# A change to a kernel

A Trainium2 kernel in raw Bass. Each change is traced through the code before it is run; then its result is given, and at the end why.

## The kernel

This version passes the check below. Parts that the changes do not touch are left out, as marked.

~~~python
from contextlib import ExitStack
import concourse.bass as bass
from concourse import mybir
def transformer_block(
    nc: bass.Bass,
    x: bass.AP,
    Wq: bass.AP,
    Wk: bass.AP,
    Wv: bass.AP,
    Wo: bass.AP,
    bo: bass.AP,
    rel_pos_bias: bass.AP,
    Wfc_s: bass.AP,
    bfc_s: bass.AP,
    Wproj_s: bass.AP,
    bproj_s: bass.AP,
    Wr: bass.AP,
    Wfc: bass.AP,
    bfc: bass.AP,
    Wproj: bass.AP,
    bproj: bass.AP,
    out: bass.AP,
):
# ... lines 24 to 28 left out
    P = 128
    B, T, D = x.shape
    H, R = rel_pos_bias.shape
    HD = Wq.shape[1]
# ... lines 33 to 38 stand in the diff
    NC = QB // CH
    E = Wr.shape[1]
    NE = E + 1
    HID = Wfc_s.shape[1]
    HB = HID // P
    NCH = NB // CH
# ... lines 45 to 47 left out
    assert (P, D, R, DH, B, NC) == (128, 128, 128, 64, 2, 2)
# ... lines 49 to 52 left out
    G_UNIT = sum(GROUPS)
    G_HEAD = B * G_UNIT
    def group_of(s, g):
        return (s // QB) * G_UNIT + sum(GROUPS[: s % QB]) + g
# ... lines 57 to 63 stand in the diff
        for _c, _pv in enumerate((PV0, PV1)):
            for _s in sorted(set(_pv)):
                PV_SLOT[QB * _b + _s] = (_b, _c, _pv.index(_s), len(_pv) - _pv[::-1].index(_s))
            WO_SLOT[QB * _b + WO[_c]] = (_b, _c)
# ... lines 68 to 71 left out
             + [(n, c) for n in (1, 2) for c in range(NC, NCH)] + [(3, c) for c in range(NCH)])
    norms_to = lambda n, c: NORMS.index((n, c)) + 1
    SHARED_USE = sorted([(s, "qk", n, b, half) for s, (n, b, half) in QK_SLOT.items()]
                        + [(s % S, "wo", -(s // S), b, c) for s, (b, c) in WO_SLOT.items()])
# ... lines 76 to 81 stand in the diff
        def sb(name, shape, dt=f32):
            return ctx.enter_context(nc.sbuf_tensor(name, shape, dt))
        def pb(name, shape):
            return ctx.enter_context(nc.psum_tensor(name, shape, f32))
        def sem(name):
            return ctx.enter_context(nc.semaphore(name))
        x_sb = sb("x_sb", [P, NB, D])
        normed = sb("normed", [P, NB, D])
        acc = sb("acc", [P, NB, D])
        nT_hi = sb("nT_hi", [P, B * T], f32r)
        nT_lo = sb("nT_lo", [P, B * T], f32r)
        wqk = sb("wqk", [P, H, 2 * DH])
# ... lines 94 to 96 left out
        wo = sb("wo", [P, H, D])
        rel = sb("rel", [H, R])
        bias_line = sb("bias_line", [H, 3 * P])
        bias_all = sb("bias_all", [P, H, 2 * P])
        bias_b = [sb(f"bias_{b}", [P, 2 * P]) for b in range(B)]
        q_hl = [sb(f"q_hl{b}", [P, T], f32r) for b in range(B)]
        k_hl = [sb(f"k_hl{b}", [P, 2, T], f32r) for b in range(B)]
        v_raw = [sb(f"v_raw{b}", [P, QB, DH]) for b in range(B)]
        v_hl = [sb(f"v_hl{b}", [P, QB, 2 * DH], f32r) for b in range(B)]
        probs = [sb(f"probs{r}", [P, T]) for r in range(4)]
        pT_hi = [sb(f"pT_hi{c}", [P, CH * (c + 1), W], f32r) for c in range(NC)]
        pT_lo = [sb(f"pT_lo{c}", [P, CH * (c + 1), W], f32r) for c in range(NC)]
        oT = [sb(f"oT{c}", [P, W]) for c in range(NC)]
        head_out = [sb(f"head_out{c}", [P, W]) for c in range(NC)]
# ... lines 111 to 114 left out
        ident = sb("ident", [P, P])
        exchange = sb("exchange", [P, P])
        stats = sb("stats", [P, NB, 6])
        mv = sb("mv", [P, NB, 2])
        var_eps = sb("var_eps", [P, NB])
        std = sb("std", [P, NB])
        newton = sb("newton", [P, NB])
        rstd = sb("rstd", [P, NB])
        wv_hi = pT_hi[1][:, 0:2, :].rearrange("p a b -> p (a b)")
        wv_lo = pT_lo[1][:, 0:2, :].rearrange("p a b -> p (a b)")
# ... lines 125 to 146 stand in the diff
        out_ps = pb("out_ps", [P, W])
        shared_ps = pb("shared_ps", [P, W])
        banks = [score_ps[:, r * W:(r + 1) * W] for r in range(4)]
        def scores_of(i):
            return score_ps[:, i * W:(i + 1) * W] if i < CH else score_ps[:, (i % 2) * T:(i % 2 + 1) * T]
# ... lines 152 to 154 left out
        act_passed = sem("act_passed")
        dve_passed = sem("dve_passed")
        pool_passed = sem("pool_passed")
        x_loaded = [sem(f"x_loaded{c}") for c in range(NCH)]
        wqk_loaded = sem("wqk_loaded")
        wv_loaded = sem("wv_loaded")
# ... lines 161 to 167 stand in the diff
        bias_turned = sem("bias_turned")
        ident_ready = sem("ident_ready")
        pool_done = sem("pool_done")
# ... lines 171 to 210 left out
        moe_w_loaded = [sem(f"moe_w_loaded{i}") for i in range(2)]
# ... lines 212 to 214 left out
        logit_psum = sem("logit_psum")
        exp_ready = sem("exp_ready")
        logit_ready = sem("logit_ready")
# ... lines 218 to 231 stand in the diff
        x_blocks = x.rearrange("b (t p) d -> p (b t) d", p=P)
        out_blocks = out.rearrange("b (t p) d -> p (b t) d", p=P)
        @block.sync
        def _(sp):
            for c in range(NCH):
                sp.dma_start(x_sb[:, CH * c:CH * (c + 1), :],
                             x_blocks[:, CH * c:CH * (c + 1), :]).then_inc(x_loaded[c], 16)
            sp.wait_ge(dve_done, 2)
            sp.dma_start(bias_dram, bias_line[:]).then_inc(bias_line_stored, 16)
            sp.wait_ge(bias_line_stored, 16)
            sp.dma_start(bias_all[:], bass.AP(bias_dram.tensor, 0, [[1, P], [3 * P, H], [1, 2 * P]]))\
              .then_inc(bias_loaded, 16)
            for r in range(2):
                sp.dma_start(wo[r * DH:(r + 1) * DH, :, :],
                             Wo.rearrange("(h d) n -> d h n", h=H)).then_inc(wo_loaded, 16)
            def store_v(t):
                sp.wait_ge(v_evac_act, t + 1)
                sp.wait_ge(v_evac_dve, t + 1)
                sp.dma_start(v_dram[t * P:(t + 1) * P, :], probs[t % 4][:]).then_inc(v_stored[t % 4], 16)
            def load_v(h, b):
                src = bass.AP(v_dram.tensor, h * DH + b * T * HD, [[HD, P], [P * HD, QB], [1, DH]])
                sp.dma_start(v_raw[b][:], src).then_inc(v_loaded[b], 16)
            def place_qk(h, b):
                sp.wait_ge(qk_lo, h * (2 * B) + 2 * b + 2)
                for part in range(2):
                    sp.dma_start(q_hl[b][part * DH:(part + 1) * DH, :].bitcast(f32),
                                 k_hl[b][0:DH, part, :].bitcast(f32)).then_inc(q_copied[b], 16)
                sp.wait_ge(q_copied[b], h * 32 + 32)
                sp.dma_start(k_hl[b][0:DH, :, :].bitcast(f32), k_hl[b][DH:P, :, :].bitcast(f32))\
                  .then_inc(k_copied[b], 16)
            def head(h, last=False):
                if not (isinstance(h, int) and h == 0):
                    sp.wait_ge(v_ready, h * B)
                load_v(h, 1)
                place_qk(h, 1)
                if not last:
                    sp.wait_ge(v_ready, h * B + 1)
# ... lines 269 to 271 left out
            for t in range(NB):
                store_v(t)
            for r in range(4):
                sp.wait_ge(v_stored[r], 16 * (NB // 4))
            load_v(0, 0)
            head(0)
            with sp.Fori(1, H - 1) as h:
                head(h)
# ... lines 280 to 298 stand in the diff
                             normed[:, CH * c:CH * (c + 1), :]).then_inc(result_stored, 16)
            sp.wait_ge(result_stored, 16 * NCH)
        @block.gpsimd
        def _(pool):
            own = [0]
            def then_wait(ins):
                own[0] += 1
                ins.then_inc(pool_done, 1)
                pool.wait_ge(pool_done, own[0])
            then_wait(pool.memset(ident[:], 0.0))
            pool.affine_select(out=ident[:], in_=ident[:], compare_op=ALU.not_equal, fill=1.0, base=0,
                               pattern=[[-1, P]], channel_multiplier=1).then_inc(ident_ready, 1)
            then_wait(pool.memset(exchange[:], 0.0))
            pool.affine_select(out=exchange[:], in_=exchange[:], compare_op=ALU.not_equal, fill=1.0,
                               base=1 - P, pattern=[[1, P]], channel_multiplier=1).then_inc(ident_ready, 1)
            def split_wqk(h):
                pool.sem_inc(pool_passed, 1)
                pool.tensor_copy(wqk_hi[:], wqk[:, h, :]).then_inc(wqk_hi_done, 1)
                pool.wait_ge(wqk_hi_done, h + 1)
                pool.sem_inc(pool_passed, 1)
                pool.tensor_tensor(wqk_lo[:], wqk[:, h, :], wqk_hi[:], ALU.subtract).then_inc(wqk_ready, 1)
            def take_bias(h, b):
                pool.sem_inc(pool_passed, 1)
                pool.tensor_copy(bias_b[b][:], bias_all[:, h, :]).then_inc(bias_ready, 1)
            def zero_pads():
                for c in range(NC):
                    for part in (pT_hi, pT_lo):
                        zero = part[c][:, CH * c + CH - 1, (CH - 2) * P:(CH - 1) * P]
                        pool.tensor_scalar(zero, ident[:], 0.0, None, ALU.mult).then_inc(zeros_ready, 1)
            def split_v(h, b):
                n = h * B + b
                pool.wait_ge(v_loaded[b], h * 16 + 16)
                pool.sem_inc(pool_passed, 1)
                pool.tensor_copy(v_hl[b][:, :, 0:DH], v_raw[b][:]).then_inc(v_hi_done, 1)
                pool.wait_ge(v_hi_done, n + 1)
                pool.tensor_tensor(v_hl[b][:, :, DH:2 * DH], v_raw[b][:], v_hl[b][:, :, 0:DH],
                                   ALU.subtract).then_inc(v_ready, 1)
            def add_head(h, b, c):
                n = h * (B * NC) + b * NC + c
                pool.wait_ge(wo_scaled, n + 1)
                if not (isinstance(n, int) and n == 0):
                    pool.wait_ge(acc_added, n)
                blocks = slice(QB * b + CH * c, QB * b + CH * (c + 1))
                pool.tensor_tensor(acc[:, blocks, :], acc[:, blocks, :],
                                   head_out[c][:].rearrange("p (t d) -> p t d", d=D), ALU.add)\
# ... lines 344 to 368 left out
            split_wqk(0)
            pool.wait_ge(wv_hi_done, 1)
            pool.tensor_tensor(wv_lo, wv[:], wv_hi, ALU.subtract).then_inc(wv_split, 1)
# ... lines 372 to 386 stand in the diff
            split_v(0, 0)
            for s in range(S):
                slot(0, s, False, False)
            with pool.Fori(1, H - 1) as h:
                for s in range(S):
                    slot(h, s, True, False)
            for s in range(S):
# ... lines 394 to 404 stand in the diff
                if s in WO_SLOT:
                    if WO_SLOT[s] == (B - 1, NC - 1):
# ... lines 407 to 420 stand in the diff
            act.dma_start(wqk[:, :, 0:DH], Wq.rearrange("p (h d) -> p h d", h=H)).then_inc(wqk_loaded, 16)
            act.dma_start(wqk[:, :, DH:2 * DH], Wk.rearrange("p (h d) -> p h d", h=H)).then_inc(wqk_loaded, 16)
            act.dma_start(wv[:], Wv).then_inc(wv_loaded, 16)
# ... lines 424 to 427 left out
            def nT_evac(n, c):
                act.wait_ge(nT_psum, n * NCH + c + 1)
                act.activation(nT_hi[:, c * W:(c + 1) * W], trans_ps[c % 2][:], ACT.Copy)\
                   .then_inc(nT_hi_ready, 1)
            def split_qk_hi(h, b, half):
                act.wait_ge(qk_psum, h * (2 * B) + 2 * b + half + 1)
                if not (isinstance(h, int) and h == 0):
                    act.wait_ge(scores_ready, h * S + QB * b + QB - S)
                act.activation(k_hl[b][:, 0, half * W:(half + 1) * W], shared_ps[:], ACT.Copy).then_inc(qk_hi, 1)
# ... lines 437 to 439 left out
            act.activation(wqk[:, :, 0:DH], wqk[:, :, 0:DH], ACT.Copy, scale=SCALE).then_inc(wqk_scaled, 1)
# ... lines 441 to 443 left out
            act.activation(wv_hi, wv[:], ACT.Copy).then_inc(wv_hi_done, 1)
# ... lines 445 to 450 left out
            bias_flat = bias_all[:].rearrange("p h c -> p (h c)")
            for t in range(NB):
# ... lines 453 to 455 left out
                act.activation(probs[t % 4][:, 0:W], banks[(2 * t) % 4], ACT.Copy).then_inc(v_evac_act, 1)
                n = t - (NB - N_TURN)
                if n >= 0:
                    act.wait_ge(bias_turn_psum, n + 1)
                    act.activation(bias_flat[:, n * W:(n + 1) * W], trans_ps[n % 2][:], ACT.Copy)\
                       .then_inc(bias_turned, 1)
            for r in range(4):
                act.wait_ge(v_stored[r], 16 * (NB // 4))
            def exp(h, s):
                n = P * (s % QB + 1)
                act.wait_ge(min_ready, h * S + s + 1)
                act.activation(probs[s % 4][:, 0:n], scores_of(s % QB)[:, 0:n], ACT.Exp,
                               bias=row_min[:, s:s + 1], scale=-1.0,
                               accum_out=row_sum[:, s:s + 1]).then_inc(probs_ready, 1)
            def split_hi(h, s):
# ... lines 471 to 473 left out
                if q == 0 and not (isinstance(u, int) and u < NC):
                    act.wait_ge(oT_psum, u - (NC - 1))
                for g in range(GROUPS[i]):
# ... lines 477 to 479 left out
                    act.activation(pT_hi[c][:, CH * g:CH * g + m, q * P:(q + 1) * P],
                                   trans_ps[k % 2][:, 0:m * P].rearrange("p (m q) -> p m q", q=P),
                                   ACT.Copy).then_inc(pT_hi_ready, 1)
            def copy_oT(h, b, c, j0, j1):
# ... lines 484 to 486 left out
                act.activation(oT[c][:], out_ps[:], ACT.Copy).then_inc(oT_ready, 1)
            def slot(h, s, carried, last):
                if s >= LAG_ACT:
                    split_hi(h, s - LAG_ACT)
                elif carried:
# ... lines 492 to 503 left out
            with act.Fori(1, H - 1) as h:
# ... lines 505 to 517 left out
            root(2, 1)
            for c in range(NC):
                nT_evac(1, c)
# ... lines 521 to 550 stand in the diff
        def _(dve):
            own = [0]
            def then_wait(ins):
                own[0] += 1
                ins.then_inc(dve_done, 1)
                dve.wait_ge(dve_done, own[0])
            dve.memset(bias_line[:, 0:P], 0.0)
            then_wait(dve.memset(bias_line[:, 2 * P:3 * P], MASKED))
# ... lines 559 to 568 stand in the diff
                then_wait(last)
                dve.tensor_scalar(var_eps[:, lo:hi], mv[:, lo:hi, 1], EPS, None, ALU.add).then_inc(var_ready, 1)
            def inverse_std(n, c):
                lo, hi = CH * c, CH * (c + 1)
                r, v, t = rstd[:, lo:hi], var_eps[:, lo:hi], newton[:, lo:hi]
                dve.wait_ge(std_ready, norms_to(n, c))
                then_wait(dve.reciprocal(r, std[:, lo:hi]))
                then_wait(dve.tensor_tensor(t, r, r, ALU.mult))
# ... lines 577 to 585 stand in the diff
                dve.wait_ge(nT_hi_ready, n * NCH + c + 1)
                dve.tensor_tensor(nT_lo[:, c * W:(c + 1) * W], trans_ps[c % 2][:],
                                  nT_hi[:, c * W:(c + 1) * W], ALU.subtract).then_inc(nT_ready, 1)
            def split_qk_lo(h, b, half):
                cols = slice(half * W, (half + 1) * W)
                dve.wait_ge(qk_hi, h * (2 * B) + 2 * b + half + 1)
                dve.tensor_tensor(k_hl[b][:, 1, cols], shared_ps[:], k_hl[b][:, 0, cols],
                                  ALU.subtract).then_inc(qk_lo, 1)
            for c in range(NCH):
                dve.wait_ge(x_loaded[c], 16)
                moments(x_sb, c)
            for c in range(NCH):
                inverse_std(0, c)
                normalise(normed, x_sb, c).then_inc(normed_ready, 1)
# ... lines 600 to 604 left out
            for t in range(NB):
# ... lines 606 to 608 left out
                dve.tensor_copy(probs[t % 4][:, W:2 * W], banks[(2 * t + 1) % 4]).then_inc(v_evac_dve, 1)
            def row_minimum(h, s):
# ... lines 611 to 622 left out
                dve.sem_inc(dve_passed, 1)
                dve.tensor_tensor_reduce(out=ps[:, n - near:n], in0=ps[:, n - near:n],
                                         in1=bias_b[b][:, 2 * P - near:2 * P], scale=1.0, scalar=start,
                                         op0=ALU.add, op1=ALU.min,
                                         accum_out=row_min[:, s:s + 1]).then_inc(min_ready, 1)
            def split_lo(h, s):
                b, i = divmod(s, QB)
                c, q = divmod(i, CH)
                for g in range(GROUPS[i]):
                    k = group_of(s, g)
                    m = min(CH, i + 1 - CH * g)
                    dst = (slice(None), slice(CH * g, CH * g + m), slice(q * P, (q + 1) * P))
                    dve.wait_ge(pT_hi_ready, h * G_HEAD + k + 1)
                    dve.tensor_tensor(pT_lo[c][dst], trans_ps[k % 2][:, 0:m * P].rearrange("p (m q) -> p m q", q=P),
                                      pT_hi[c][dst], ALU.subtract).then_inc(pT_ready, 1)
# ... lines 638 to 643 left out
            def scale_head(h, b, c):
# ... lines 645 to 647 left out
                if not (isinstance(n, int) and n < NC):
                    dve.wait_ge(acc_added, n - (NC - 1))
                blocks = slice(QB * b + CH * c, QB * b + CH * (c + 1))
                dve.tensor_tensor(head_out[c][:].rearrange("p (t d) -> p t d", d=D),
                                  shared_ps[:].rearrange("p (t d) -> p t d", d=D),
                                  row_inv[:, blocks].unsqueeze(2).broadcast_to([P, CH, D]),
                                  ALU.mult).then_inc(wo_scaled, 1)
            def slot(h, s, carried, last):
# ... lines 656 to 658 left out
                elif carried:
# ... lines 660 to 671 left out
            with dve.Fori(1, H - 1) as h:
# ... lines 673 to 676 left out
            def norm_chunks(chunks):
                for c in chunks:
                    moments(acc, c)
                for c in chunks:
                    lo, hi = CH * c, CH * (c + 1)
                    inverse_std(1, c)
                    dve.tensor_tensor(shift[:, lo:hi], mv[:, lo:hi, 0], rstd[:, lo:hi], ALU.mult)
                    for t in range(lo, hi):
                        last = dve.scalar_tensor_tensor(out=x_sb[:, t, :], in0=acc[:, t, :],
                                                        scalar=rstd[:, t:t + 1], in1=x_sb[:, t, :],
                                                        op0=ALU.mult, op1=ALU.add)
                    then_wait(last)
                    moments(x_sb, c)
                for c in chunks:
                    inverse_std(2, c)
                    normalise(normed, x_sb, c).then_inc(normed_ready, 1)
# ... lines 693 to 701 left out
                    norm_chunks([0])
            norm_chunks([1])
            for c in range(NC):
# ... lines 705 to 738 stand in the diff
            dve.wait_ge(logit_psum, 1)
            lps = out_ps[:, 0:NB * E].rearrange("p (t e) -> p t e", e=E)
            each = lambda a: a.unsqueeze(2).broadcast_to([P, NB, E])
            then_wait(dve.tensor_reduce(top[0][:], lps, AX, ALU.max))
            dve.tensor_tensor(logit[:], lps, each(top[0][:]), ALU.subtract).then_inc(logit_ready, 1)
            dve.wait_ge(exp_ready, 1)
            prefer = order[:].unsqueeze(1).broadcast_to([P, NB, E])
            for i in range(2):
                then_wait(dve.tensor_reduce(top[i][:], rank[:], AX, ALU.max))
                then_wait(dve.tensor_tensor(pick[i][:], rank[:], each(top[i][:]), ALU.is_equal))
                then_wait(dve.tensor_tensor(pick[i][:], pick[i][:], prefer, ALU.mult))
                then_wait(dve.tensor_reduce(first[:], pick[i][:], AX, ALU.max))
                then_wait(dve.tensor_tensor(pick[i][:], pick[i][:], each(first[:]), ALU.is_equal))
                if i == 0:
                    then_wait(dve.scalar_tensor_tensor(
                        out=rank[:].rearrange("p t e -> p (t e)"), in0=pick[0][:].rearrange("p t e -> p (t e)"),
                        scalar=-2.0, in1=rank[:].rearrange("p t e -> p (t e)"), op0=ALU.mult, op1=ALU.add))
            then_wait(dve.tensor_tensor(first[:], top[0][:], top[1][:], ALU.add))
            then_wait(dve.reciprocal(first[:], first[:]))
# ... lines 758 to 788 stand in the diff
        def _(pe):
            def three(dst, w_hi, w_lo, m_hi, m_lo, start=True, stop=True):
                pe.matmul(dst, w_hi, m_hi, start=start, stop=False)
                pe.matmul(dst, w_hi, m_lo, start=False, stop=False)
                return pe.matmul(dst, w_lo, m_hi, start=False, stop=stop)
            def transposes(n, c):
# ... lines 795 to 797 left out
                for j in range(CH):
                    last = pe.transpose(trans_ps[c % 2][:, j * P:(j + 1) * P], normed[:, CH * c + j, :], ident[:])
                last.then_inc(nT_psum, 1)
            def project_qk(h, b, half):
                pe.wait_ge(wqk_ready, h + 1)
                cols = slice(b * T + half * W, b * T + (half + 1) * W)
                three(shared_ps[:], wqk_hi[:], wqk_lo[:], nT_hi[:, cols], nT_lo[:, cols]).then_inc(qk_psum, 1)
# ... lines 805 to 812 left out
            bias_flat = bias_all[:].rearrange("p h c -> p (h c)")
            pe.wait_ge(wv_split, 1)
            for t in range(NB):
                if t % CH == 0:
                    pe.wait_ge(nT_ready, t // CH + 1)
                for half in range(2):
                    if t >= 2:
                        pe.wait_ge(v_evac_act if half == 0 else v_evac_dve, t - 1)
                    cols, rows = slice(half * W, (half + 1) * W), slice(t * P, (t + 1) * P)
                    three(banks[(2 * t + half) % 4], nT_hi[:, rows], nT_lo[:, rows],
                          wv_hi[:, cols], wv_lo[:, cols]).then_inc(v_psum, 1)
                n = t - (NB - N_TURN)
                if n >= 0:
# ... lines 826 to 831 left out
                    pe.matmul(trans_ps[n % 2][:], exchange[:], bias_flat[:, n * W:(n + 1) * W],
                              start=True, stop=True).then_inc(bias_turn_psum, 1)
            def wait_shared(h, s, last):
                uses = [u for u in SHARED_USE if u[0] < s and not (isinstance(h, int) and h == 0 and u[2] < 0)
                        and not (last and u[2] > 0)]
                if isinstance(h, int) and h == 0 and not uses:
                    pe.wait_ge(qk_lo, NC)
                    return
                _, kind, n, b, part = uses[-1] if uses else SHARED_USE[-1]
                n = h + n if uses else h - 1
                if kind == "qk":
# ... lines 843 to 845 left out
            def scores(h, s):
# ... lines 847 to 849 left out
                if not (isinstance(h, int) and h == 0 and s < CH):
# ... lines 851 to 889 left out
            def project_out(h, b, c, j0, j1):
                if j0 == 0:
                    pe.wait_ge(oT_ready, h * (B * NC) + b * NC + c + 1)
                for j in range(j0, j1):
                    last = pe.matmul(shared_ps[:, j * P:(j + 1) * P], oT[c][:, j * P:(j + 1) * P],
# ... lines 895 to 897 left out
            def fillers(h, s, last):
                first = isinstance(h, int) and h == 0
                pieces = []
                for n, at in ((h - 1, s + S), (h, s)):
                    if at >= S and first:
# ... lines 903 to 926 left out
            for r in range(2):
                pe.wait_ge((v_evac_act, v_evac_dve)[r], NB)
# ... lines 929 to 931 left out
            with pe.Fori(1, H - 1) as h:
# ... lines 933 to 946 left out
            def logits():
                pe.wait_ge(wr_ready, 1)
                pe.wait_ge(nT_ready, 2 * NCH)
                for t in range(NB):
                    rows = slice(t * P, (t + 1) * P)
                    last = three(out_ps[:, t * E:(t + 1) * E], nT_hi[:, rows], nT_lo[:, rows], wr_hi[:], wr_lo[:])
                last.then_inc(logit_psum, 1)
            def hidden_units(e, c, i):
                for k in range(HB):
                    if not (isinstance(e, int) and e == 0 and c == 0):
                        pe.wait_ge(hidden_ready, e * (NCH * HB) + (c - 1) * HB + k + 1)
                    ws, ts = slice(k * P, (k + 1) * P), slice(c * W, (c + 1) * W)
# ... lines 959 to 972 stand in the diff
                for c in range(NCH):
                    hidden_units(e, c, i)
                    if c:
                        second_layer(e, c - 1, i)
                    else:
                        second_layer(before, NCH - 1, 1 - i)
# ... lines 979 to 998 stand in the diff
                hidden_units(0, c, 0)
# ... lines 1000 to 1020 stand in the diff
def kernel(**inputs):
    import numpy as _np
    import concourse.bacc as _bacc
# ... lines 1024 to 1027 left out
    for name in _INS:
        a = _np.ascontiguousarray(inputs[name])
        arrays[f"in_{name}"] = a
        args.append(nc.dram_tensor(f"in_{name}", a.shape, _mybir.dt.from_np(a.dtype), kind="ExternalInput").ap())
    shape = inputs["L0_attn_x"].shape
    args.append(nc.dram_tensor("out_0", shape, _mybir.dt.float32, kind="ExternalOutput").ap())
# ... lines 1034 to 1036 left out
~~~

## The check

Each version is built for the chip and then run in the instruction-level simulator with its race detector on. The run must end, and the outputs must be finite and agree with the reference within bounds. A version can fail by a data race, a semaphore race, a deadlock, NaN or inf, wrong values, a read of memory that it has not written, or a refusal by the build. The simulator fills memory that was never written with NaN and refuses most reads of bytes that still belong to an earlier tile.

## Change 1, to the kernel above

~~~diff
--- before.py
+++ after.py
@@ -33,6 +33,7 @@
     DH = HD // H
     NB = B * T // P
     QB = T // P
+    HI_BY_ACT = 2
     S = B * QB
     CH = 4
     W = CH * P
@@ -57,7 +58,7 @@
     PV_SLOT = {}
     WO_SLOT = {}
     PV0 = [7, 8, 9, 9]
-    PV1 = [10, 11, 12, 12, 12, 13, 13, 13]
+    PV1 = [11, 11, 11, 11, 13, 13, 13, 13]
     WO = [11, 15]
     QK = [0, 1]
     for _b in range(B):
@@ -76,6 +77,7 @@
     assert len({u[0] for u in SHARED_USE}) == len(SHARED_USE)
     N_TURN = H * 2 * P // W
     v_dram = nc.dram_tensor("v_scratch", (B * T, HD), f32, kind="Internal").ap()
+    gate_dram = nc.dram_tensor("gate_scratch", (E, B * T), f32, kind="Internal").ap()
     bias_dram = nc.dram_tensor("bias_scratch", (H, 3 * P), f32, kind="Internal").ap()
     ctx = ExitStack()
     with ctx:
@@ -125,22 +127,29 @@
         wfc_raw = [sb(f"wfc_raw{i}", [P, HID]) for i in range(2)]
         wfc_hi = [pT_hi[0][:, i, :] for i in range(2)]
         wfc_lo = [pT_lo[0][:, i, :] for i in range(2)]
-        wproj = [sb(f"wproj{i}", [P, HB, D]) for i in range(2)]
-        bfc_rows = sb("bfc_rows", [NE * HB, P])
-        bfc_cols = sb("bfc_cols", [P, NE * HB])
-        hidden = [[probs[2 * i + j] for j in range(2)] for i in range(2)]
+        wproj_raw = [sb(f"wproj_raw{i}", [P, HB, D]) for i in range(2)]
+        wproj_hi = [pT_hi[0][:, 2 + i, :].rearrange("p (k d) -> p k d", d=D) for i in range(2)]
+        wproj_lo = [pT_lo[0][:, 2 + i, :].rearrange("p (k d) -> p k d", d=D) for i in range(2)]
+        layer_bias = sb("layer_bias", [NE * HB + NE, P])
+        layer_bias_T = sb("layer_bias_T", [P, NE * HB + NE])
+        hidden = [[probs[2 * i + k // 2][:, (k % 2) * W:(k % 2 + 1) * W] for k in range(HB)] for i in range(2)]
+        hidden_hi = [[pT_hi[1][:, HB * i + k, :] for k in range(HB)] for i in range(2)]
+        hidden_lo = [[pT_lo[1][:, HB * i + k, :] for k in range(HB)] for i in range(2)]
         wr = sb("wr", [P, E])
         wr_hi = sb("wr_hi", [P, E], f32r)
         wr_lo = sb("wr_lo", [P, E], f32r)
-        bproj_blocks = sb("bproj_blocks", [CH * NE, W])
         logit = sb("logit", [P, NB, E])
         rank = sb("rank", [P, NB, E])
         pick = [sb(f"pick{i}", [P, NB, E]) for i in range(2)]
         order = sb("order", [P, E])
         top = [sb(f"top{i}", [P, NB]) for i in range(2)]
         first = sb("first", [P, NB])
-        gate = sb("gate", [P, NB, NE])
-        gate_T = wqk[0:CH * NE, 0:CH, :]
+        gate = sb("gate", [P, NB, E])
+        gate_T = wqk[0:CH * E, 0:CH, :]
+        gate_rows = [bias_all[:, i * (B * T // (2 * P)):(i + 1) * (B * T // (2 * P)), :].rearrange("p h c -> p (h c)")
+                     for i in range(2)]
+        gated = [head_out[c] for c in range(2)]
+        acc_T = acc[:].rearrange("p t d -> p (t d)")
         shift = sb("shift", [P, NB])
         score_ps = pb("score_ps", [P, 2 * T])
         trans_ps = [pb(f"trans_ps{r}", [P, W]) for r in range(2)]
@@ -161,7 +170,6 @@
         wo_loaded = sem("wo_loaded")
         rel_loaded = sem("rel_loaded")
         small_loaded = sem("small_loaded")
-        blocks_zeroed = sem("blocks_zeroed")
         bias_line_stored = sem("bias_line_stored")
         bias_loaded = sem("bias_loaded")
         bias_turn_psum = sem("bias_turn_psum")
@@ -218,14 +226,21 @@
         gate_ready = sem("gate_ready")
         gate_T_psum = sem("gate_T_psum")
         gate_T_ready = sem("gate_T_ready")
-        bias_added = sem("bias_added")
-        bias_psum = sem("bias_psum")
-        bfc_T_psum = sem("bfc_T_psum")
-        bfc_ready = sem("bfc_ready")
+        layer_bias_psum = sem("layer_bias_psum")
+        layer_bias_ready = sem("layer_bias_ready")
         fc_psum = sem("fc_psum")
+        wproj_hi_done = sem("wproj_hi_done")
+        wproj_ready = sem("wproj_ready")
         hidden_ready = sem("hidden_ready")
+        hidden_hi_act = sem("hidden_hi_act")
+        hidden_hi_dve = sem("hidden_hi_dve")
+        hidden_lo_ready = sem("hidden_lo_ready")
         moe_psum = sem("moe_psum")
+        gated_ready = sem("gated_ready")
         moe_added = sem("moe_added")
+        gates_stored = sem("gates_stored")
+        gates_loaded = [sem(f"gates_loaded{i}") for i in range(2)]
+        moe_out_psum = sem("moe_out_psum")
         result_ready = sem("result_ready")
         result_stored = sem("result_stored")
         block = ctx.enter_context(nc.Block())
@@ -280,19 +295,32 @@
             head(H - 1, last=True)
             def load_expert(i, wf, wp):
                 sp.dma_start(wfc_raw[i][:], wf).then_inc(moe_w_loaded[i], 16)
-                sp.dma_start(wproj[i][:], wp).then_inc(moe_w_loaded[i], 16)
+                sp.dma_start(wproj_raw[i][:], wp).then_inc(moe_w_loaded[i], 16)
             load_expert(0, Wfc_s, Wproj_s.rearrange("(k p) n -> p k n", p=P))
             load_expert(1, Wfc[0, :, :], Wproj[0, :, :].rearrange("(k p) n -> p k n", p=P))
             def expert_src(e):
                 return (bass.AP(Wfc.tensor, (e - 1) * (D * HID), [[HID, P], [1, HID]]),
                         bass.AP(Wproj.tensor, (e - 1) * (D * HID), [[D, P], [P * D, HB], [1, D]]))
             def reload(e, i):
-                sp.wait_ge(moe_psum, (e - 1) * NCH)
+                sp.wait_ge(wproj_ready, e - 1)
                 load_expert(i, *expert_src(e))
-            with sp.Fori(2, NE - 1, 2) as e:
-                reload(e, 0)
-                reload(e + 1, 1)
-            reload(NE - 1, 0)
+            def load_gates(e, i):
+                if not (isinstance(e, int) and e <= 2):
+                    sp.wait_ge(gated_ready, (e - 1) * NCH)
+                sp.dma_start(gate_rows[i], bass.AP(gate_dram.tensor, (e - 1) * (B * T), [[0, P], [1, B * T]]))\
+                  .then_inc(gates_loaded[i], 16)
+            reload(2, 0)
+            sp.wait_ge(gate_T_ready, 1)
+            for j in range(CH):
+                sp.dma_start(bass.AP(gate_dram.tensor, j * P, [[B * T, E], [W, NCH], [1, P]]),
+                             gate_T[j * E:(j + 1) * E, :, :]).then_inc(gates_stored, 16)
+            sp.wait_ge(gates_stored, 16 * CH)
+            load_gates(1, 1)
+            load_gates(2, 0)
+            with sp.Fori(3, NE - 1, 2) as e:
+                for i in range(2):
+                    reload(e + i, 1 - i)
+                    load_gates(e + i, 1 - i)
             for c in range(NCH):
                 sp.wait_ge(result_ready, c + 1)
                 sp.dma_start(out_blocks[:, CH * c:CH * (c + 1), :],
@@ -372,15 +400,12 @@
             zero_pads()
             pool.dma_start(acc[:], bass.AP(bo.tensor, 0, [[0, P], [0, NB], [1, D]])).then_inc(acc_started, 16)
             pool.dma_start(wr[:], Wr).then_inc(small_loaded, 16)
-            pool.dma_start(bfc_rows[0:HB, :], bfc_s.rearrange("(k p) -> k p", p=P)).then_inc(small_loaded, 16)
-            pool.dma_start(bfc_rows[HB:NE * HB, :], bfc.rearrange("e (k p) -> (e k) p", p=P)).then_inc(small_loaded, 16)
-            pool.memset(bproj_blocks[:], 0.0).then_inc(blocks_zeroed, 1)
-            pool.wait_ge(blocks_zeroed, 1)
-            for j in range(CH):
-                row, cols = j * NE, slice(j * D, (j + 1) * D)
-                pool.dma_start(bproj_blocks[row:row + 1, cols],
-                               bproj_s.rearrange("(a n) -> a n", a=1)).then_inc(small_loaded, 16)
-                pool.dma_start(bproj_blocks[row + 1:row + NE, cols], bproj).then_inc(small_loaded, 16)
+            for first_row, biases in ((0, bfc_s.rearrange("(k p) -> k p", p=P)),
+                                      (HB, bfc.rearrange("e (k p) -> (e k) p", p=P)),
+                                      (NE * HB, bproj_s.rearrange("(a n) -> a n", a=1)),
+                                      (NE * HB + 1, bproj)):
+                pool.dma_start(layer_bias[first_row:first_row + biases.shape[0], :], biases)\
+                    .then_inc(small_loaded, 16)
             pool.wait_ge(bias_turned, N_TURN)
             take_bias(0, 0)
             pool.wait_ge(acc_started, 16)
@@ -394,11 +419,33 @@
                 slot(H - 1, s, True, True)
             def split_wfc(e, i):
                 pool.wait_ge(moe_w_loaded[i], (e - i) * 16 + 32)
+                if not (isinstance(e, int) and e < 2):
+                    pool.wait_ge(fc_psum, (e - 1) * (NCH * HB))
                 pool.sem_inc(pool_passed, 1)
                 pool.tensor_copy(wfc_hi[i], wfc_raw[i][:]).then_inc(wfc_hi_done, 1)
                 pool.wait_ge(wfc_hi_done, e + 1)
                 pool.tensor_tensor(wfc_lo[i], wfc_raw[i][:], wfc_hi[i], ALU.subtract).then_inc(wfc_ready, 1)
-            pool.wait_ge(small_loaded, 16 * (3 + 2 * CH))
+            def split_wproj(e, i):
+                if not (isinstance(e, int) and e < 2):
+                    pool.wait_ge(moe_psum, (e - 1) * NCH)
+                pool.sem_inc(pool_passed, 1)
+                pool.tensor_copy(wproj_hi[i], wproj_raw[i][:]).then_inc(wproj_hi_done, 1)
+                pool.wait_ge(wproj_hi_done, e + 1)
+                pool.tensor_tensor(wproj_lo[i], wproj_raw[i][:], wproj_hi[i], ALU.subtract).then_inc(wproj_ready, 1)
+            def add_expert(e, c):
+                pool.wait_ge(gated_ready, e * NCH + c + 1)
+                if not (isinstance(e, int) and e == 1):
+                    pool.wait_ge(moe_added, (e - 2) * NCH + c + 1)
+                cols = slice(c * W, (c + 1) * W)
+                pool.sem_inc(pool_passed, 1)
+                pool.tensor_tensor(acc_T[:, cols], acc_T[:, cols], gated[c % 2][:], ALU.add).then_inc(moe_added, 1)
+            def expert(e, i):
+                split_wfc(e + 1, i)
+                add_expert(e, 0)
+                split_wproj(e + 1, i)
+                for c in range(1, NCH):
+                    add_expert(e, c)
+            pool.wait_ge(small_loaded, 16 * 5)
             then_wait(pool.tensor_copy(wr_hi[:], wr[:]))
             pool.tensor_tensor(wr_lo[:], wr[:], wr_hi[:], ALU.subtract).then_inc(wr_ready, 1)
             for s in range(S, TAIL):
@@ -407,14 +454,15 @@
                         pool.wait_ge(oT_psum, H * B * NC - 1)
                         split_wfc(0, 0)
                     add_head(H - 1, *WO_SLOT[s])
+            split_wproj(0, 0)
             split_wfc(1, 1)
-            def resplit(e, i):
-                pool.wait_ge(fc_psum, (e - 1) * (NCH * HB))
-                split_wfc(e, i)
-            with pool.Fori(2, NE - 1, 2) as e:
-                resplit(e, 0)
-                resplit(e + 1, 1)
-            resplit(NE - 1, 0)
+            split_wproj(1, 1)
+            expert(1, 0)
+            with pool.Fori(2, NE - 2, 2) as e:
+                expert(e, 1)
+                expert(e + 1, 0)
+            for c in range(NCH):
+                add_expert(NE - 1, c)
         @block.scalar
         def _(act):
             act.dma_start(rel[:], rel_pos_bias).then_inc(rel_loaded, 16)
@@ -521,30 +569,36 @@
             for n in (1, 2):
                 for c in range(NC, NCH):
                     root(n, c)
-            def gelu(e, c, i):
-                for k in range(HB):
-                    act.wait_ge(fc_psum, e * (NCH * HB) + c * HB + k + 1)
+            def hidden_units(e, c):
+                def high(k):
+                    act.wait_ge(hidden_ready, e * (NCH * HB) + c * HB + k + 1)
                     if k == 0 and not (isinstance(e, int) and e == 0 and c < 2):
                         act.wait_ge(moe_psum, e * NCH + c - 1)
                     act.sem_inc(act_passed, 1)
-                    act.activation(hidden[c % 2][k // 2][:, (k % 2) * W:(k % 2 + 1) * W], banks[k],
-                                   ACT.Gelu_apprx_tanh, bias=bfc_cols[:, bass.ds(e * HB + k, 1)]).then_inc(hidden_ready, 1)
-            act.wait_ge(bfc_T_psum, 1)
-            act.activation(bfc_cols[:], shared_ps[:, 0:NE * HB], ACT.Copy).then_inc(bfc_ready, 1)
-            act.wait_ge(bfc_ready, 1)
-            gelu(0, 0, 0)
-            gelu(0, 1, 0)
+                    act.activation(hidden_hi[c % 2][k], hidden[c % 2][k], ACT.Copy).then_inc(hidden_hi_act, 1)
+                for k in range(HB):
+                    act.wait_ge(fc_psum, e * (NCH * HB) + c * HB + k + 1)
+                    if not (isinstance(e, int) and e == 0 and c < 2):
+                        act.wait_ge(hidden_lo_ready, e * (NCH * HB) + (c - 2) * HB + k + 1)
+                    act.sem_inc(act_passed, 1)
+                    act.activation(hidden[c % 2][k], banks[k], ACT.Gelu_apprx_tanh,
+                                   bias=layer_bias_T[:, bass.ds(e * HB + k, 1)]).then_inc(hidden_ready, 1)
+                    if 0 < k <= HI_BY_ACT:
+                        high(k - 1)
+            act.wait_ge(layer_bias_psum, 1)
+            act.activation(layer_bias_T[:], shared_ps[:, 0:NE * HB + NE], ACT.Copy).then_inc(layer_bias_ready, 1)
+            act.wait_ge(layer_bias_ready, 1)
+            hidden_units(0, 0)
+            hidden_units(0, 1)
             for c in range(NC, NCH):
                 nT_evac(1, c)
             act.wait_ge(logit_ready, 1)
             act.activation(rank[:], logit[:], ACT.Exp).then_inc(exp_ready, 1)
-            gelu(0, 2, 0)
-            gelu(0, 3, 0)
-            with act.Fori(1, NE - 1, 2) as e:
+            hidden_units(0, 2)
+            hidden_units(0, 3)
+            with act.Fori(1, NE) as e:
                 for c in range(NCH):
-                    gelu(e, c, 1)
-                for c in range(NCH):
-                    gelu(e + 1, c, 0)
+                    hidden_units(e, c)
             for c in range(NCH):
                 root(3, c)
         @block.vector
@@ -559,10 +613,10 @@
             dve.wait_ge(rel_loaded, 16)
             then_wait(dve.tensor_scalar(bias_line[:, P:2 * P], rel[:], rel[:, 0:1], SCALE,
                                         ALU.subtract, ALU.mult))
-            def moments(src, c):
+            def moments(src, c, first=0):
                 lo, hi = CH * c, CH * (c + 1)
                 for t in range(lo, hi):
-                    last = dve.bn_stats(stats[:, t, :], src[:, t, :])
+                    last = dve.bn_stats(stats[:, t, :], src[:, t - first, :])
                 then_wait(last)
                 for t in range(lo, hi):
                     last = dve.bn_aggr(mv[:, t, :], stats[:, t, :])
@@ -577,9 +631,9 @@
                 then_wait(dve.tensor_tensor(t, t, v, ALU.mult))
                 then_wait(dve.tensor_scalar(t, t, -0.5, 1.5, ALU.mult, ALU.add))
                 then_wait(dve.tensor_tensor(r, r, t, ALU.mult))
-            def normalise(dst, src, c):
+            def normalise(dst, src, c, first=0):
                 for t in range(CH * c, CH * (c + 1)):
-                    last = dve.tensor_scalar(dst[:, t, :], src[:, t, :], mv[:, t, 0:1], rstd[:, t:t + 1],
+                    last = dve.tensor_scalar(dst[:, t, :], src[:, t - first, :], mv[:, t, 0:1], rstd[:, t:t + 1],
                                              ALU.subtract, ALU.mult)
                 return last
             def nT_evac(n, c):
@@ -705,34 +759,41 @@
                 nT_evac(1, c)
             dve.wait_ge(acc_added, H * B * NC)
             norm_chunks(range(NC, NCH))
+            def split_hidden(e, c):
+                for k in range(HB):
+                    raw, hi, lo = (a[c % 2][k] for a in (hidden, hidden_hi, hidden_lo))
+                    if k == 0 and not (isinstance(e, int) and e == 0 and c < 2):
+                        dve.wait_ge(moe_psum, e * NCH + c - 1)
+                    if k < HI_BY_ACT:
+                        dve.wait_ge(hidden_hi_act, (e * NCH + c) * HI_BY_ACT + k + 1)
+                    else:
+                        dve.wait_ge(hidden_ready, e * (NCH * HB) + c * HB + k + 1)
+                        dve.sem_inc(dve_passed, 1)
+                        dve.tensor_copy(hi, raw).then_inc(hidden_hi_dve, 1)
+                        dve.wait_ge(hidden_hi_dve, (e * NCH + c) * (HB - HI_BY_ACT) + k - HI_BY_ACT + 1)
+                    dve.sem_inc(dve_passed, 1)
+                    dve.tensor_tensor(lo, raw, hi, ALU.subtract).then_inc(hidden_lo_ready, 1)
+            def gate_expert(e, c, i):
+                cols = slice(c * W, (c + 1) * W)
+                bias = layer_bias_T[:, bass.ds(NE * HB + e, 1)]
+                dve.wait_ge(moe_psum, e * NCH + c + 1)
+                if isinstance(e, int) and e == 0:
+                    dve.tensor_scalar(acc_T[:, cols], trans_ps[c % 2][:], bias, None, ALU.add)\
+                       .then_inc(gated_ready, 1)
+                    return
+                if c == 0:
+                    dve.wait_ge(gates_loaded[i], (e + i) * 8)
+                if not (isinstance(e, int) and e == 1 and c < 2):
+                    dve.wait_ge(moe_added, (e - 1) * NCH + c - 1)
+                dve.sem_inc(dve_passed, 1)
+                dve.scalar_tensor_tensor(out=gated[c % 2][:], in0=trans_ps[c % 2][:], scalar=bias,
+                                         in1=gate_rows[i][:, cols], op0=ALU.add, op1=ALU.mult)\
+                   .then_inc(gated_ready, 1)
+            dve.wait_ge(layer_bias_ready, 1)
+            split_hidden(0, 0)
             for c in range(NC, NCH):
                 nT_evac(1, c)
-            def add_expert(e, c):
-                dve.wait_ge(moe_psum, e * NCH + c + 1)
-                if not (isinstance(e, int) and e == 0):
-                    dve.wait_ge(moe_added, e * NCH + c - NCH + 1)
-                elif c == NCH - 1:
-                    dve.wait_ge(bias_added, NCH)
-                for j in range(CH):
-                    t = CH * c + j
-                    product = trans_ps[c % 2][:, j * P:(j + 1) * P]
-                    if isinstance(e, int) and e == 0 and c < NCH - 1:
-                        last = dve.tensor_copy(acc[:, t, :], product)
-                    else:
-                        last = dve.scalar_tensor_tensor(out=acc[:, t, :], in0=product,
-                                                        scalar=gate[:, t, bass.ds(e, 1)], in1=acc[:, t, :],
-                                                        op0=ALU.mult, op1=ALU.add)
-                last.then_inc(moe_added, 1)
-            def add_biases(c):
-                dve.wait_ge(bias_psum, c + 1)
-                product = (shared_ps, out_ps)[c % 2][:].rearrange("p (t d) -> p t d", d=D)
-                blocks = acc[:, CH * c:CH * (c + 1), :]
-                if c < NCH - 1:
-                    dve.wait_ge(moe_added, c + 1)
-                    dve.tensor_tensor(blocks, blocks, product, ALU.add).then_inc(bias_added, 1)
-                else:
-                    dve.tensor_copy(blocks, product).then_inc(bias_added, 1)
-            add_expert(0, 0)
+            split_hidden(0, 1)
             for k in range(E):
                 last = dve.memset(order[:, k:k + 1], float(E - k))
             then_wait(last)
@@ -758,31 +819,37 @@
             for i in range(2):
                 then_wait(dve.tensor_tensor(top[i][:], top[i][:], first[:], ALU.mult))
                 then_wait(dve.tensor_tensor(pick[i][:], pick[i][:], each(top[i][:]), ALU.mult))
-            then_wait(dve.memset(gate[:, :, 0:1], 1.0))
-            dve.tensor_tensor(gate[:, :, 1:NE], pick[0][:], pick[1][:], ALU.add).then_inc(gate_ready, 1)
-            add_expert(0, 1)
+            dve.tensor_tensor(gate[:], pick[0][:], pick[1][:], ALU.add).then_inc(gate_ready, 1)
+            gate_expert(0, 0, 0)
+            split_hidden(0, 2)
+            gate_expert(0, 1, 0)
             dve.wait_ge(gate_T_psum, 1)
-            dve.tensor_copy(gate_T, out_ps[0:CH * NE, :].rearrange("p (c q) -> p c q", q=P))\
+            dve.tensor_copy(gate_T, out_ps[0:CH * E, :].rearrange("p (c q) -> p c q", q=P))\
                .then_inc(gate_T_ready, 1)
-            add_biases(0)
-            add_biases(1)
-            add_expert(0, 2)
-            add_biases(2)
-            add_biases(3)
+            split_hidden(0, 3)
+            gate_expert(0, 2, 0)
             for t in range(NB):
                 dve.tensor_scalar(x_sb[:, t, :], x_sb[:, t, :], shift[:, t:t + 1], None, ALU.subtract)
-            add_expert(0, 3)
-            dve.wait_ge(bias_added, NCH)
-            with dve.Fori(1, NE - 1) as e:
+            def expert(e, i, before):
                 for c in range(NCH):
-                    add_expert(e, c)
+                    split_hidden(e, c)
+                    if c:
+                        gate_expert(e, c - 1, i)
+                    else:
+                        gate_expert(before, NCH - 1, 1 - i)
+            expert(1, 1, 0)
+            with dve.Fori(2, NE - 2, 2) as e:
+                expert(e, 0, e - 1)
+                expert(e + 1, 1, e)
+            expert(NE - 1, 0, NE - 2)
+            gate_expert(NE - 1, NCH - 1, 0)
             for c in range(NCH):
-                add_expert(NE - 1, c)
-                dve.wait_ge(moe_added, (NE - 1) * NCH + c + 1)
-                moments(acc, c)
+                blocks = slice(CH * c, CH * (c + 1))
+                moe_out = banks[c].rearrange("p (t d) -> p t d", d=D)
+                dve.wait_ge(moe_out_psum, c + 1)
+                moments(moe_out, c, CH * c)
                 inverse_std(3, c)
-                then_wait(normalise(normed, acc, c))
-                blocks = slice(CH * c, CH * (c + 1))
+                then_wait(normalise(normed, moe_out, c, CH * c))
                 dve.tensor_tensor(normed[:, blocks, :], normed[:, blocks, :], x_sb[:, blocks, :], ALU.add)\
                    .then_inc(result_ready, 1)
         @block.tensor
@@ -959,14 +1026,14 @@
                     three(banks[k], wfc_hi[i][:, ws], wfc_lo[i][:, ws], nT_hi[:, ts], nT_lo[:, ts])\
                         .then_inc(fc_psum, 1)
             def second_layer(e, c, i):
-                pe.wait_ge(hidden_ready, e * (NCH * HB) + c * HB + HB)
+                pe.wait_ge(hidden_lo_ready, e * (NCH * HB) + c * HB + HB)
+                if c == 0:
+                    pe.wait_ge(wproj_ready, e + 1)
                 if not (isinstance(e, int) and e == 0 and c < 2):
-                    pe.wait_ge(moe_added, e * NCH + c - 1)
-                for j in range(CH):
-                    for k in range(HB):
-                        o = (k % 2) * W + j * P
-                        last = pe.matmul(trans_ps[c % 2][:, j * P:(j + 1) * P], hidden[c % 2][k // 2][:, o:o + P],
-                                         wproj[i][:, k, :], start=k == 0, stop=k == HB - 1)
+                    pe.wait_ge(gated_ready, e * NCH + c - 1)
+                for k in range(HB):
+                    last = three(trans_ps[c % 2][:], wproj_hi[i][:, k, :], wproj_lo[i][:, k, :],
+                                 hidden_hi[c % 2][k], hidden_lo[c % 2][k], start=k == 0, stop=k == HB - 1)
                 last.then_inc(moe_psum, 1)
             def expert(e, i, before):
                 pe.wait_ge(wfc_ready, e + 1)
@@ -979,20 +1046,15 @@
             def transpose_gates():
                 pe.wait_ge(gate_ready, 1)
                 for c in range(NCH):
-                    last = pe.transpose(out_ps[0:CH * NE, c * P:(c + 1) * P],
+                    last = pe.transpose(out_ps[0:CH * E, c * P:(c + 1) * P],
                                         gate[:, CH * c:CH * (c + 1), :].rearrange("p j e -> p (j e)"), ident[:])
                 last.then_inc(gate_T_psum, 1)
-            def gated_biases(c):
-                pe.wait_ge(gate_T_ready, 1)
-                if c >= 2:
-                    pe.wait_ge(bias_added, c - 1)
-                pe.matmul((shared_ps, out_ps)[c % 2][:], gate_T[:, c, :], bproj_blocks[:],
-                          start=True, stop=True).then_inc(bias_psum, 1)
             for c in range(NC):
                 transposes(1, c)
             pe.wait_ge(wo_scaled, H * B * NC)
-            pe.wait_ge(small_loaded, 16 * (3 + 2 * CH))
-            pe.transpose(shared_ps[:, 0:NE * HB], bfc_rows[:], ident[0:NE * HB, 0:NE * HB]).then_inc(bfc_T_psum, 1)
+            pe.wait_ge(small_loaded, 16 * 5)
+            rows = NE * HB + NE
+            pe.transpose(shared_ps[:, 0:rows], layer_bias[:], ident[0:rows, 0:rows]).then_inc(layer_bias_psum, 1)
             pe.wait_ge(wfc_ready, 1)
             for c in range(NC):
                 pe.wait_ge(nT_ready, NCH + c + 1)
@@ -1000,21 +1062,23 @@
             for c in range(NC, NCH):
                 transposes(1, c)
             pe.wait_ge(nT_ready, 2 * NCH)
+            logits()
             second_layer(0, 0, 0)
-            logits()
             hidden_units(0, 2, 0)
             second_layer(0, 1, 0)
+            hidden_units(0, 3, 0)
             transpose_gates()
-            hidden_units(0, 3, 0)
-            gated_biases(0)
-            gated_biases(1)
             second_layer(0, 2, 0)
-            gated_biases(2)
-            gated_biases(3)
             with pe.Fori(1, NE - 1, 2) as e:
                 expert(e, 1, e - 1)
                 expert(e + 1, 0, e)
             second_layer(NE - 1, NCH - 1, 0)
+            for c in range(NCH):
+                pe.wait_ge(moe_added, (NE - 2) * NCH + c + 1)
+                for j in range(CH):
+                    t = CH * c + j
+                    last = pe.transpose(banks[c][:, j * P:(j + 1) * P], acc_T[:, t * P:(t + 1) * P], ident[:])
+                last.then_inc(moe_out_psum, 1)
 _INS = ["L0_attn_x", "L0_attn_Wq", "L0_attn_Wk", "L0_attn_Wv", "L0_attn_Wo", "L0_attn_bo",
         "L0_attn_rel_pos_bias", "L0_ffn_Wfc_s", "L0_ffn_bfc_s", "L0_ffn_Wproj_s", "L0_ffn_bproj_s",
         "L0_ffn_Wr", "L0_ffn_Wfc", "L0_ffn_bfc", "L0_ffn_Wproj", "L0_ffn_bproj"]
~~~

### Trace

**Step 1. Hunks in order.**
- `HI_BY_ACT = 2`; `PV1` becomes `[11]*4 + [13]*4`.
- `gate_dram` (E, B*T) is added in DRAM.
- Buffers: `wproj_raw`; `wproj_hi/lo` in `pT_hi/lo[0]` rows 2 and 3; `layer_bias`, `layer_bias_T`; `hidden` split per k; `hidden_hi/lo` in `pT_hi/lo[1]`; `gate` loses a column; `gate_rows` in `bias_all`; `gated` is `head_out`; `acc_T` views `acc`. `bproj_blocks` is removed.
- Semaphores: the bias ones are replaced; new ones cover wproj, hidden hi/lo, gated, gates and moe_out.
- SP: `reload` waits on `wproj_ready`; gate rows are stored and broadcast.
- Pool: four bias loads, `split_wproj`, `add_expert`, new loop.
- ACT: gelu plus `high`. DVE: `split_hidden`, `gate_expert`, final norm from PSUM.
- PE: `second_layer` gives the transposed product; `logits` moves earlier; final transposes go into `banks`.

**Step 2. Sizes.** The assert gives P=D=128, DH=64, QB=8, T=1024, NB=16, NCH=4, W=512. `hidden` over four `probs` tiles of 1024 columns makes HB=4. V is evacuated as 1024 columns, so HD=1024 and H=16. E is not printed; the PE loop `Fori(1, NE - 1, 2)` in pairs needs E even. With E=8, NE=9: `layer_bias` is [45,128], `gate_T` is [32,4,128], and `gate_rows[i]` is heads 8i..8i+7, exactly 2048 columns. `pT_hi[0]` has 4 rows (0,1 wfc; 2,3 wproj); `pT_hi[1]` has 8 rows, filled by 4i+k. SBUF shrinks, since the 2 KiB `bproj_blocks` goes.

**Step 3. PV1.** `PV_SLOT` now has pieces (0,4) at 11 and (4,8) at 13. Are blocks 2 and 3 now early, at 11 instead of 12? They belong to the first transpose group (blocks 0..3), which block 0 already needed at slot 10. Blocks 4..7 move no earlier, and the last piece stays at 13. The PV wait lines are left out.

**Step 4. Mathematics and layout.** `three(trans_ps, wproj_hi[:,k,:], ..., hidden_hi, ...)` gives Wproj^T·hidden, [D, tokens], with start only at k=0. The layer-bias column `NE*HB + e` is per D partition: row 36 holds `bproj_s` and 37 onward `bproj`, matching the loads. `(product + bias) * gate_rows` is right. For the gates, `gate_T` row j*E+e, chunk c, column q goes to e*2048 + c*512 + j*128 + q, which is token (4c+j)*128+q. The final transposes turn `acc_T` block t into [token, D], and `src[:, t - first, :]` indexes 0..3 within `banks[c]`. Closed.

**Step 5. Operands.** `gate_expert` reads one PSUM tensor, an SBUF tensor and a pointer scalar; the PSUM page of the Trainium skill forbids only a second PSUM tensor input. Pool touches only SBUF. `hidden_hi/lo` and the wproj halves are written as f32r by copies and subtracts. Each matmul output is one 2 KiB bank.

**Step 6. Hidden pipeline.** Let n=4e+c. ACT's gelu waits `hidden_lo_ready` at 4(n-2)+k+1 before reusing `hidden[c%2][k]`: for (1,0), 8+k+1, chunk (0,2). `high(0)` waits `moe_psum` n-1, which covers PE's reads of chunk n-2; `high(1)` follows it. DVE has the same wait at k=0. `hidden_hi_act` counts 2n+k+1 and `hidden_hi_dve` 2n+k-1, two each per chunk. Is raw written before the DVE subtract for k<2? `high` waits `hidden_ready`, so yes.

**Step 7. First contents.** `probs` and `pT[1]` held attention data. ACT begins after `layer_bias_psum`, which PE issues after `wait_ge(wo_scaled, H*B*NC)`; DVE has waited for every `acc_added`. `pT_hi[0]`: Pool waits `oT_psum` at H*B*NC-1, which leaves only a c=1 unit outstanding, so the c=0 buffer is free. `bias_all` and `wqk` are overwritten only after the gate chain, after attention.

**Step 8. Prologue order.** PE: hidden(0,0), hidden(0,1), transposes 2 and 3, logits, second(0,0), hidden(0,2), second(0,1), hidden(0,3), gate transposes, second(0,2). DVE: split(0,0), evacuations 2 and 3, split(0,1), routing, gate(0,0), split(0,2), gate(0,1), gate_T copy, split(0,3), gate(0,2). Could DVE block ahead of an evacuation PE needs? split(0,0) needs only fc chunk 0 and ACT's first call, both ahead of the transposes. The `gate_T_psum` wait needs hidden(0,3), hence gelu of chunk 2, which needs lo of chunk 0. ACT's chunk 3 needs `moe_psum` 2, issued earlier. No cycle.

**Step 9. Steady loop.** PE second(n) needs `gated_ready` n-1; DVE runs split(n) then gate(n-1), so gate(n-2) precedes. For `gated`, gate(1,2) waits `moe_added` 1, gate(1,3) in the loop 2, gate(2,0) 3: each is the add two chunks back. Pool `add_expert(2,c)` waits `moe_added` c+1, the same chunk's previous add. `acc_T` is first written by gate(0,c), and `gated_ready` 5+c covers it.

**Step 10. Weights and Pool.** `split_wfc(2,0)` waits load 64 and `fc_psum` 16; `split_wproj(2,0)` waits `moe_psum` 4: expert 0's users in both cases. In general `expert(e)` splits wfc(e+1) first, so PE can run hidden(e+1,0) and then second(e,3), which `add_expert(e,3)` needs; wproj(e+1) follows only `add_expert(e,0)`. No cycle. Trips: Pool 1, pairs 2,4,6, then 8; DVE 1, pairs 2,4,6, then 8; PE pairs 1,3,5,7; ACT 1..8; SP 2, then pairs 3,5,7. All reach 8.

**Step 11. SP.** `reload(e)` waits `wproj_ready` e-1, the split of expert e-2. Does that cover `wfc_raw`? That split is earlier on Pool, a strict FIFO queue by the PSUM page, and each Q7 core finishes its share in order. Gate rows for e=3 wait `gated_ready` 8, experts 0 and 1 consumed. `gates_loaded` waits (e+i)*8 are 16, 16, 32, 32 for e=1..4. `reload(4,0)` sits behind `load_gates(3,1)`, whose gated 8 needs hidden(2,0), whose weights came from `reload(2,0)`. The gate store is waited at 64, the full count of four DMAs, before any read.

**Step 12. Tail.** PE transposes into `banks[c]` after `moe_added` (NE-2)*4+c+1. ACT's last reads of `banks` end before `hidden_lo_ready` lets second(8,3) issue. DVE reads bank c while PE writes later banks, so no collision. `small_loaded` is five DMAs, 80. The removed semaphores' printed waits are gone too; `gate_T_ready` is now waited by SP.

**Step 13. Weighing.** No fault was found. The riskiest new access is `high` and `split_hidden` overwriting `hidden_hi/lo` under PE's reads, closed by `wait_ge(moe_psum, e * NCH + c - 1)`. Left-out attention lines around PV1 carry some doubt. The forecast is that the version passes.

Verdict before the run: it passes the check (chance of passing: 84 in 100).

### Result

The version passed the check.

## Why change 1 passed

A near version deadlocked:

~~~text
DeadlockException: Deadlock detected!
simulate(): machine quiescent with 15 timeline(s) still parked — deadlock:
  The program has branches, so an instruction said to be still to come may never run.
  Core 0: PE is stuck at I-4822 (Matmult, kernel.py:858): hidden_ready (Sem180) is 128 and must be >= 129. Everything found on this core that adds to it has run; ACT I-1437 (Activation, kernel.py:584) is the last in program order.
  Core 0: DVE is stuck at I-3045 (EventSemaphore, just before kernel.py:775): hidden_hi_act (Sem181) is 64 and must be >= 65. Everything found on this core that adds to it has run; ACT I-1431 (Activation, kernel.py:578) is the last in program ord
~~~

From that version to this one:

~~~diff
--- before.py
+++ after.py
@@ -597,5 +597,5 @@
             hidden_units(0, 2)
             hidden_units(0, 3)
-            with act.Fori(1, NE - 1) as e:
+            with act.Fori(1, NE) as e:
                 for c in range(NCH):
                     hidden_units(e, c)
~~~

The change turns ACT's loop from two experts a trip, `act.Fori(1, NE - 1, 2)`, into one expert a trip. The exclusive bound must therefore rise to `act.Fori(1, NE)`, or the last expert gets no GELU. With HB = 4 and NCH = 4, each expert adds 16 to `hidden_ready` and 4·`HI_BY_ACT` = 8 to `hidden_hi_act`.

The near version kept `NE - 1`. Its totals stop at 128 and 64: eight experts, 0 to 7, which gives NE = 9. PE waits for 129, which is `e * (NCH * HB) + (c - 1) * HB + k + 1` at e = 8, c = 1, k = 0. DVE waits for 65, which is `(e * NCH + c) * HI_BY_ACT + k + 1` at e = 8, c = 0, k = 0. ACT was the only engine adding to either count, so both stayed parked.

In the passing version the trips are 1 to 8. PE, DVE, Pool and SP also reach expert 8 by their own bounds. The rule comes from the code: every producer's loop, together with its calls outside the loop, must cover every expert that its consumers wait for. The message confirms it.

That the remaining cross-engine waits are also sound is shown by the pass for the simulator only; a chip run is not run.

The trace in hindsight. The forecast was right. Step 10 decided it: it listed the trips of all five engines and found "ACT 1..8", the very count the near version lacked. E is not printed; step 2 took E = 8 by example, and the near message's 128 = 8·16 confirms NE = 9. Step 3 rested partly on left-out PV wait lines; the pass settles that doubt in the simulator. Step 13 named the overwrite of `hidden_hi/lo` as the riskiest access; the near failure lay in the trip count, which step 10 had closed.

To carry over. When a loop that took two experts a trip is rewritten to take one, recompute its exclusive end, and compare the last index and the final semaphore total with every engine that waits on it.
